# A change to a kernel

A Trainium2 kernel in Tile for eight cores. Each change is traced through the code before it is run; then its result is given, and at the end why.

## The inputs

From the reference program:

~~~python
kernel_name = 'mk_adj_ffn_d1_adj_r2_8495fe'
~~~

The reference program's inputs, by name, type and shape, before any split over the cores:

~~~text
x: bfloat16 [128, 128, 128]
adj: bfloat16 [128, 128, 128]
L0_gnn_Wq: bfloat16 [128, 128]
L0_gnn_bq: bfloat16 [128]
L0_gnn_Wk: bfloat16 [128, 128]
L0_gnn_bk: bfloat16 [128]
L0_gnn_Wv: bfloat16 [128, 128]
L0_gnn_bv: bfloat16 [128]
L0_gnn_Wo: bfloat16 [128, 128]
L0_gnn_bo: bfloat16 [128]
L0_ffn_Wr: bfloat16 [128, 8]
L0_ffn_W1s: bfloat16 [128, 512]
L0_ffn_b1s: bfloat16 [512]
L0_ffn_W2s: bfloat16 [512, 128]
L0_ffn_b2s: bfloat16 [128]
L0_ffn_W1p: bfloat16 [8, 128, 512]
L0_ffn_b1p: bfloat16 [8, 512]
L0_ffn_W2p: bfloat16 [8, 512, 128]
L0_ffn_b2p: bfloat16 [8, 128]
~~~

## The kernel

This version passes the check below.

~~~python
from concourse import mybir
import concourse.bass as bass
F32 = mybir.dt.float32
BF16 = mybir.dt.bfloat16
I32 = mybir.dt.int32
U32 = mybir.dt.uint32
ALU = mybir.AluOpType
ACTF = mybir.ActivationFunctionType
AX = mybir.AxisListType
NEG = -9000000000000000.0
NG = 16
GRP = 4
NGRP = NG // GRP
SPG = 2
CAP = SPG * GRP * 128
NB = (2 * CAP + 8 * 127) // 128
NBP = (NB + 1) // 2
W = GRP * 128
def input_shard_spec():
    ax = ("core_a", "core_b", "hbm")
    return {"x": (ax, None, None), "adj": (ax, None, None)}
def bc(ap, shape):
    return ap.to_broadcast(shape)
def kernel(tc, ins, outs):
    nc = tc.nc
    out = outs[0]
    x, adj = ins["x"], ins["adj"]
    V, S, P, T, SY = nc.vector, nc.scalar, nc.gpsimd, nc.tensor, nc.sync
    with tc.sbuf_pool(name="const", bufs=1) as cp, tc.sbuf_pool(name="work", bufs=2) as wp, tc.psum_pool(
        name="ps", bufs=1
    ) as pp, tc.tile_pool(name="dram", bufs=1, space=bass.MemoryType.DRAM) as dp, tc.manual_schedule(
        engines={mybir.EngineType.Activation, mybir.EngineType.PE, mybir.EngineType.DVE}
    ):
        def big(shape, name):
            return pp.tile(shape, F32, name=name, tag="S", bufs=3)
        def small(shape, name, dt=F32):
            return pp.tile(shape, dt, name=name, tag="M", bufs=2)
        xa = [cp.tile([128, GRP, 128], BF16, name=f"xa{g}") for g in range(NGRP)]
        xr = [cp.tile([128, GRP, 128], BF16, name=f"xr{g}") for g in range(NGRP)]
        ad = [cp.tile([128, GRP, 128], BF16, name=f"ad{g}") for g in range(NGRP)]
        wqkv = cp.tile([128, 3, 128], BF16, name="wqkv")
        wo = cp.tile([128, 128], BF16, name="wo")
        brow = cp.tile([128, 128], BF16, name="brow")
        bcol = cp.tile([128, 3], BF16, name="bcol")
        wr = cp.tile([128, 8], BF16, name="wr")
        w1 = cp.tile([128, 9, 512], BF16, name="w1")
        w1f = cp.tile([128, 9, 512], BF16, name="w1f")
        w2 = cp.tile([128, 9, 4, 128], BF16, name="w2")
        b1 = cp.tile([1, 9, 512], BF16, name="b1")
        b2 = cp.tile([9, 128], BF16, name="b2")
        def gs(g):
            return slice(g * GRP, (g + 1) * GRP)
        def ld_x(g):
            SY.dma_start(out=xa[g][:], in_=x[gs(g), :, :].rearrange("g n d -> n g d"))
        def ld_adj(g):
            SY.dma_start(out=ad[g][:], in_=adj[gs(g), :, :].rearrange("g n d -> n g d"))
        def ld_xr(g):
            SY.dma_start(out=xr[g][:], in_=x[gs(g), :, :].rearrange("g (a j) d -> (g a) j d", j=GRP))
        ld_x(0)
        S.dma_start(out=wqkv[:, 0, :], in_=ins["L0_gnn_Wq"][:, :])
        S.dma_start(out=wqkv[:, 1, :], in_=ins["L0_gnn_Wk"][:, :])
        ld_adj(0)
        S.dma_start(out=bcol[:, 0:1], in_=ins["L0_gnn_bq"][:].unsqueeze(1))
        S.dma_start(out=bcol[:, 1:2], in_=ins["L0_gnn_bk"][:].unsqueeze(1))
        S.dma_start(out=wqkv[:, 2, :], in_=ins["L0_gnn_Wv"][:, :])
        S.dma_start(out=bcol[:, 2:3], in_=ins["L0_gnn_bv"][:].unsqueeze(1))
        ld_x(1)
        ld_adj(1)
        SY.dma_start(out=brow[:], in_=ins["L0_gnn_bo"][:].partition_broadcast(128))
        SY.dma_start(out=wo[:], in_=ins["L0_gnn_Wo"][:, :])
        SY.dma_start(out=wr[:], in_=ins["L0_ffn_Wr"][:, :])
        ld_xr(0)
        SY.dma_start(out=w1[:, 8, :], in_=ins["L0_ffn_W1s"][:, :])
        SY.dma_start(out=b1[:, 0:8, :], in_=ins["L0_ffn_b1p"][:, :].unsqueeze(0))
        SY.dma_start(out=b1[:, 8:9, :], in_=ins["L0_ffn_b1s"][:].unsqueeze(0).unsqueeze(0))
        SY.dma_start(out=b2[0:8, :], in_=ins["L0_ffn_b2p"][:, :])
        SY.dma_start(out=b2[8:9, :], in_=ins["L0_ffn_b2s"][:].unsqueeze(0))
        SY.dma_start(out=w1[:, 0:8, :], in_=ins["L0_ffn_W1p"][:, :, :].rearrange("e d f -> d e f"))
        ld_x(2)
        ld_xr(1)
        SY.dma_start(out=w2[:, 8, :, :], in_=ins["L0_ffn_W2s"][:, :].rearrange("(c f) d -> f c d", c=4))
        for e in range(8):
            SY.dma_start(out=w2[:, e, :, :], in_=ins["L0_ffn_W2p"][e, :, :].rearrange("(c f) d -> f c d", c=4))
        ld_adj(2)
        ld_x(3)
        ld_xr(2)
        ld_adj(3)
        ld_xr(3)
        fill = cp.tile([128, 512], BF16, name="fill")
        V.memset(fill[:], 0.0)
        ident = cp.tile([128, 128], BF16, name="ident")
        P.memset(ident[:], 1.0)
        P.affine_select(
            out=ident[:], in_=ident[:], pattern=[[-1, 128]], compare_op=ALU.is_equal, fill=0.0, base=0, channel_multiplier=1
        )
        mhalf = cp.tile([128, GRP, 1], F32, name="mhalf")
        P.memset(mhalf[:], -0.5)
        pi = cp.tile([128, 1], I32, name="pi")
        P.iota(pi[:], pattern=[[0, 1]], base=0, channel_multiplier=1)
        pv4 = cp.tile([128, 1], I32, name="pv4")
        V.tensor_scalar(pv4[:], pi[:], 4, 3, ALU.logical_shift_right, ALU.bitwise_and)
        hm = cp.tile([128, 4], F32, name="hm")
        for v in range(4):
            V.tensor_scalar(hm[:, v : v + 1], pv4[:], v, None, ALU.is_equal)
        bcf = cp.tile([128, 3], F32, name="bcf")
        io8 = cp.tile([128, GRP, 8], F32, name="io8")
        P.iota(io8[:], pattern=[[0, GRP], [1, 8]], base=0, channel_multiplier=0, allow_small_or_imprecise_dtypes=True)
        upper = cp.tile([128, 128], BF16, name="upper")
        P.memset(upper[:], 1.0)
        P.affine_select(
            out=upper[:], in_=upper[:], pattern=[[1, 128]], compare_op=ALU.is_gt, fill=0.0, base=0, channel_multiplier=-1
        )
        ecap = cp.tile([128, GRP, 8], F32, name="ecap")
        P.iota(ecap[:], pattern=[[0, GRP], [CAP, 8]], base=0, channel_multiplier=0, allow_small_or_imprecise_dtypes=True)
        lower8 = cp.tile([128, 8, 8], F32, name="lower8")
        P.memset(lower8[:], 1.0)
        P.affine_select(
            out=lower8[:], in_=lower8[:], pattern=[[1, 8], [-1, 8]], compare_op=ALU.is_ge, fill=0.0, base=0, channel_multiplier=0
        )
        iob = cp.tile([128, 2 * NBP, 8], F32, name="iob")
        P.iota(iob[:], pattern=[[1, 2 * NBP], [0, 8]], base=0, channel_multiplier=0, allow_small_or_imprecise_dtypes=True)
        zero = cp.tile([128, 512], BF16, name="zero")
        P.memset(zero[:], 0.0)
        xbuf = dp.tile([8 * CAP, 128], BF16, name="xbuf")
        ybuf = dp.tile([2 * NBP * 128, 128], BF16, name="ybuf")
        cen = cp.tile([128, 128], BF16, name="cen")
        V.tensor_scalar(cen[:], ident[:], -1.0 / 128, None, ALU.add)
        rinv = cp.tile([1, 128], BF16, name="rinv")
        V.memset(rinv[:], 1.0 / 128)
        ones = cp.tile([128, 128], BF16, name="ones")
        V.memset(ones[:], 1.0)
        x1 = [cp.tile([128, GRP, 128], F32, name=f"x1_{g}") for g in range(NGRP)]
        x2T = [cp.tile([128, W], BF16, name=f"x2T{g}") for g in range(NGRP)]
        gate = [cp.tile([128, GRP, 8], F32, name=f"gate{g}") for g in range(NGRP)]
        gT = [cp.tile([9, W], BF16, name=f"gT{g}") for g in range(NGRP)]
        wrs = cp.tile([128, 8], F32, name="wrs")
        vaug = [cp.tile([128, GRP, 8, 17], BF16, name=f"vaug{i}") for i in range(NGRP)]
        for v in vaug:
            P.memset(v[:, :, :, 16:17], 1.0)
        cbo = cp.tile([128, 128], F32, name="cbo")
        def ln_stats(src, tag, shift):
            st = wp.tile([128, GRP, 6], F32, name="lnst", tag=tag + "st")
            mv = wp.tile([128, GRP, 2], F32, name="lnmv", tag=tag + "mv")
            rs = wp.tile([128, GRP, 1], F32, name="lnrs", tag=tag + "rs")
            for j in range(GRP):
                V.bn_stats(st[:, j, :], src[:, j, :])
            for j in range(GRP):
                V.bn_aggr(mv[:, j, :], st[:, j, :])
            P.tensor_scalar(rs[:], mv[:, :, 1:2], 1e-5, None, ALU.add)
            P.tensor_tensor(rs[:], rs[:], mhalf[:], ALU.pow)
            if not shift:
                return mv, rs
            nb = wp.tile([128, GRP, 1], F32, name="lnnb", tag=tag + "nb")
            P.tensor_tensor(nb[:], mv[:, :, 0:1], rs[:], ALU.mult)
            P.tensor_scalar(nb[:], nb[:], -1.0, shift, ALU.mult, ALU.add)
            return rs, nb
        pre = {}
        def biases():
            V.tensor_copy(bcf[:, 1:3], bcol[:, 1:3])
            V.tensor_scalar(bcf[:, 0:1], bcol[:, 0:1], 0.25, None, ALU.mult)
        def outbias():
            pw = small([128, 128], "pbo")
            T.matmul(pw[:], lhsT=bc(bcol[:, 2:3], [128, 128]), rhs=wo[:], start=True, stop=True)
            V.tensor_tensor(cbo[:], pw[:], brow[:], ALU.add)
        def prologue(g):
            pre[g] = ln_stats(xa[g], "a", 0.0)
        def prologue1(g):
            mv, rs = pre[g]
            xn = wp.tile([128, GRP, 128], BF16, name="xn")
            for j in range(GRP):
                V.tensor_scalar(xn[:, j, :], xa[g][:, j, :], mv[:, j, 0:1], rs[:, j, :], ALU.subtract, ALU.mult)
            mb = wp.tile([128, GRP, 128], BF16, name="mb", bufs=3)
            V.tensor_scalar(mb[:], ad[g][:], 0.0, NEG, ALU.is_le, ALU.mult)
            if g == 0:
                biases()
            pre[g] = (xn, mb)
        def prologue2(g):
            xn, mb = pre[g]
            pt = small([128, GRP, 128], "pt", BF16)
            for j in range(GRP):
                T.transpose(pt[:, j, :], xn[:, j, :], ident[:])
            xT = wp.tile([128, W], BF16, name="xT")
            S.copy(xT[:], pt[:].rearrange("p a b -> p (a b)"))
            pre[g] = (xT, mb)
        def prologue3(g):
            xT, mb = pre[g]
            qb = wp.tile([128, W], BF16, name="qb")
            qT = wp.tile([128, GRP, 4, 128], BF16, name="qT", bufs=3)
            kT = wp.tile([128, W], BF16, name="kT", bufs=3)
            pq = small([128, W], "pq")
            T.matmul(pq[:], lhsT=wqkv[:, 0, :], rhs=xT[:], start=True, stop=True)
            S.activation(qb[:], pq[:], ACTF.Identity, bias=bcf[:, 0:1], scale=0.25)
            for v in range(4):
                (V if g < 2 else P).tensor_scalar(
                    qT[:, :, v, :], qb[:].rearrange("p (g n) -> p g n", g=GRP), hm[:, v : v + 1], None, ALU.mult
                )
            pre[g] = (xT, mb, qT, kT)
        def prologue4(g):
            xT, mb, qT, kT = pre[g]
            pk = small([128, W], "pk")
            T.matmul(pk[:], lhsT=wqkv[:, 1, :], rhs=xT[:], start=True, stop=True)
            S.activation(kT[:], pk[:], ACTF.Identity, bias=bcf[:, 1:2])
            pv = small([128, GRP, 128], "pv")
            for j in range(GRP):
                T.matmul(pv[:, j, :], lhsT=xT[:, j * 128 : (j + 1) * 128], rhs=wqkv[:, 2, :], start=True, stop=True)
            S.copy(vaug[g][:, :, :, 0:16], pv[:].rearrange("p g (h d) -> p g h d", h=8))
            pre[g] = (mb, qT, kT)
        aos = {}
        gr = {}
        def p1mask(n):
            g, a = divmod(n, GRP)
            mb = pre[g][0]
            s1 = big([128, 2, 4, 128], "s1")
            for i in range(2 if n % 2 == 0 else 0):
                T.matmul(
                    s1[:, i],
                    lhsT=ident[:],
                    rhs=bc(mb[:, a, :].unsqueeze(1), [128, 4, 128]),
                    start=True,
                    stop=False,
                    skip_group_check=True,
                )
            gr[n] = [s1]
        def p1scores(n):
            g, a = divmod(n, GRP)
            mb, qT, kT = pre[g]
            ns = slice(a * 128, a * 128 + 128)
            s1 = gr[n][0]
            for v in range(4):
                for i in range(2):
                    r = slice(64 * i, 64 * i + 64)
                    T.matmul(
                        s1[:, i, v, :],
                        lhsT=qT[r, a, v, :],
                        rhs=kT[r, ns],
                        start=n % 2 == 1,
                        stop=True,
                        skip_group_check=True,
                        tile_position=(64 * i, 0),
                    )
            nmb = wp.tile([128, 2, 4], BF16, name="nmb", bufs=4)
            if n % 2 == 0:
                V.tensor_reduce(nmb[:], s1[:], axis=AX.X, op=ALU.max, negate=True)
            else:
                dump = wp.tile([128, 2, 4, 128], BF16, name="dump")
                for i in range(2):
                    for v in range(4):
                        V.tensor_tensor_reduce(
                            dump[:, i, v, :],
                            s1[:, i, v, :],
                            mb[:, a, :],
                            -1.0,
                            3.0e38,
                            op0=ALU.add,
                            op1=ALU.min,
                            accum_out=nmb[:, i, v : v + 1],
                        )
            gr[n] = [nmb]
        def p2mask(n):
            g, a = divmod(n, GRP)
            mb = pre[g][0]
            s2 = big([128, 2, 4, 128], "s2")
            for i in range(2):
                T.matmul(
                    s2[:, i],
                    lhsT=mb[:, a, :],
                    rhs=bc(ident[:].unsqueeze(1), [128, 4, 128]),
                    start=True,
                    stop=False,
                    skip_group_check=True,
                )
            gr[n].append(s2)
        def p2scores(n):
            g, a = divmod(n, GRP)
            mb, qT, kT = pre[g]
            ns = slice(a * 128, a * 128 + 128)
            s2 = gr[n][1]
            for i in range(2):
                r = slice(64 * i, 64 * i + 64)
                T.matmul(
                    s2[:, i],
                    lhsT=kT[r, ns],
                    rhs=qT[r, a],
                    start=False,
                    stop=False,
                    skip_group_check=True,
                    tile_position=(64 * i, 0),
                )
        def p2max(n):
            nmb, s2 = gr[n]
            for i in range(2):
                for v in range(4):
                    T.matmul(
                        s2[:, i, v, :],
                        lhsT=bc(nmb[:, i, v : v + 1], [128, 128]),
                        rhs=ident[:],
                        start=False,
                        stop=True,
                        skip_group_check=True,
                    )
            pT = wp.tile([128, 8, 128], BF16, name="pT", bufs=3)
            S.activation(pT[:], s2[:].rearrange("p i v n -> p (i v) n"), ACTF.Exp)
            gr[n] = [pT]
        def values(n):
            g, a = divmod(n, GRP)
            if a == 0:
                aos[g] = wp.tile([128, GRP, 128], BF16, name="ao")
            ao = aos[g]
            pT = gr[n][0]
            po = small([128, 8, 17], "po")
            for h in range(8):
                T.matmul(po[:, h, :], lhsT=pT[:, h, :], rhs=vaug[g][:, a, h, :], start=True, stop=True)
            rc = wp.tile([128, 8, 1], F32, name="rc")
            V.reciprocal(rc[:], po[:, :, 16:17])
            V.tensor_tensor(
                ao[:, a, :].rearrange("p (h d) -> p h d", h=8), po[:, :, 0:16], bc(rc[:], [128, 8, 16]), ALU.mult
            )
        def tail1(g):
            ao = aos[g]
            xb = wp.tile([128, GRP, 128], F32, name="xb")
            P.tensor_tensor(xb[:], xr[g][:], bc(cbo[:].unsqueeze(1), [128, GRP, 128]), ALU.add)
            pt2 = small([128, GRP, 128], "pt2", BF16)
            for j in range(GRP):
                T.transpose(pt2[:, j, :], ao[:, j, :], ident[:])
            aoT = wp.tile([128, GRP, 32, 4], BF16, name="aoT")
            S.copy(aoT[:].rearrange("p g a j -> p (g a j)"), pt2[:].rearrange("p a b -> p (a b)"))
            aos[g] = aoT, xb
        def tail1b(g):
            aoT, xb = aos[g]
            px = small([128, GRP, 128], "px")
            for j in range(GRP):
                T.matmul(px[:, j, :], lhsT=aoT[:, :, :, j], rhs=wo[:], start=True, stop=True)
            V.tensor_tensor(x1[g][:], px[:], xb[:], ALU.add)
        def tail1c(g):
            aos[g] = ln_stats(x1[g], "b", 1.0)
        def tail1d(g):
            rs, nb = aos[g]
            x2 = wp.tile([128, GRP, 128], BF16, name="x2", bufs=3)
            x2s[g] = x2
            for j in range(GRP):
                V.tensor_scalar(x2[:, j, :], x1[g][:, j, :], rs[:, j, :], nb[:, j, :], ALU.mult, ALU.add)
            aos[g] = x2
        def tail2(g):
            x2 = aos[g]
            pt3 = small([128, GRP, 128], "pt3", BF16)
            for j in range(GRP):
                T.transpose(pt3[:, j, :], x2[:, j, :], ident[:])
            S.copy(x2T[g][:], pt3[:].rearrange("p a b -> p (a b)"))
        sent, wws, x2s, scatters = {}, {}, {}, []
        def ins_of(i):
            return getattr(i, "ins", i)
        def after(i, q):
            tc.add_manual_dep(
                ins_of(i),
                ins_of(q).name,
                mybir.DependencyInfo(mybir.DependencyClass.Sync, mybir.DependencyReason.DATA),
                reason="rows of the dispatch buffer",
            )
        def prefill():
            scatters.append(
                SY.dma_start(
                    out=xbuf[:, :].rearrange("(p a r) d -> p a (r d)", p=128, a=8 * CAP // 512),
                    in_=bc(zero[:].unsqueeze(1), [128, 8 * CAP // 512, 512]),
                )
            )
        def rank(g):
            oh, mk, ms = sent[g]
            pr = small([128, GRP, 8], "pr")
            for j in range(GRP):
                T.matmul(pr[:, j, :], lhsT=upper[:], rhs=mk[:, j, :], start=True, stop=False, skip_group_check=True)
                for q in range(j):
                    T.matmul(pr[:, j, :], lhsT=ones[:], rhs=mk[:, q, :], start=False, stop=False, skip_group_check=True)
                for h in range(g):
                    T.matmul(
                        pr[:, j, :], lhsT=ones[:], rhs=sent[h][2][:], start=False, stop=False, skip_group_check=True
                    )
                T.matmul(pr[:, j, :], lhsT=fill[:, 0:128], rhs=mk[:, j, :], start=False, stop=True, skip_group_check=True)
            rk = cp.tile([128, GRP, 8], F32, name=f"rk{g}")
            V.tensor_copy(rk[:], pr[:])
            sl = wp.tile([128, GRP, 8], F32, name="sl")
            V.tensor_tensor(sl[:], rk[:], ecap[:], ALU.add)
            sm = wp.tile([128, 2, GRP, 8], F32, name="slm")
            V.tensor_tensor(sm[:], oh[:], bc(sl[:].unsqueeze(1), [128, 2, GRP, 8]), ALU.mult)
            sf = wp.tile([128, 2, GRP], F32, name="slf")
            V.tensor_reduce(sf[:], sm[:], axis=AX.X, op=ALU.add)
            si = wp.tile([128, 2, GRP], I32, name="sli")
            V.tensor_copy(si[:], sf[:])
            m2 = wp.tile([128, 2, 8], BF16, name="m2")
            V.tensor_tensor(m2[:], mk[:, 0:2, :], mk[:, 2:4, :], ALU.add)
            V.tensor_tensor(ms[:], m2[:, 0, :], m2[:, 1, :], ALU.add)
            sent[g].append(rk)
            for c in range(2):
                for j in range(GRP):
                    i = P.indirect_dma_start(
                        out=xbuf[:, :],
                        out_offset=bass.IndirectOffsetOnAxis(ap=si[:, c, j : j + 1], axis=0),
                        in_=x2s[g][:, j, :],
                        in_offset=None,
                    )
                    for q in scatters[1:]:
                        tc.declare_no_dep(ins_of(i), ins_of(q), reason="every choice has a row of its own")
                    after(i, scatters[0])
                    scatters.append(i)
        tab = {}
        def blocks():
            pc = small([128, 8], "pc")
            for h in range(SPG):
                T.matmul(pc[:], lhsT=ones[:], rhs=sent[h][2][:], start=(h == 0), stop=(h == SPG - 1))
            ni = cp.tile([128, 8], I32, name="ni")
            V.tensor_copy(ni[:], pc[:])
            V.tensor_scalar(ni[:], ni[:], 127, None, ALU.add)
            V.tensor_scalar(ni[:], ni[:], 7, None, ALU.logical_shift_right)
            nf = cp.tile([128, 8], F32, name="nf")
            V.tensor_copy(nf[:], ni[:])
            tri = cp.tile([128, 8, 8], F32, name="tri")
            V.tensor_tensor(tri[:], lower8[:], bc(nf[:].unsqueeze(1), [128, 8, 8]), ALU.mult)
            inc = cp.tile([128, 8], F32, name="inc")
            V.tensor_reduce(inc[:], tri[:], axis=AX.X, op=ALU.add)
            le = cp.tile([128, 2 * NBP, 8], F32, name="le")
            V.tensor_tensor(le[:], bc(inc[:].unsqueeze(1), [128, 2 * NBP, 8]), iob[:], ALU.is_le)
            tf = cp.tile([128, 2, 2 * NBP], F32, name="tf")
            V.tensor_reduce(tf[:, 0, :], le[:], axis=AX.X, op=ALU.add)
            V.tensor_tensor(le[:], le[:], bc(nf[:].unsqueeze(1), [128, 2 * NBP, 8]), ALU.mult)
            V.tensor_reduce(tf[:, 1, :], le[:], axis=AX.X, op=ALU.add)
            V.tensor_scalar(tf[:, 0, :], tf[:, 0, :], 7.0, None, ALU.min)
            V.tensor_tensor(tf[:, 1, :], iob[:, :, 0], tf[:, 1, :], ALU.subtract)
            V.tensor_scalar(tf[:, 1, :], tf[:, 1, :], CAP / 128 - 1.0, 128.0, ALU.min, ALU.mult)
            t2 = cp.tile([128, 2 * NBP], F32, name="t2")
            V.tensor_scalar(t2[:], tf[:, 0, :], float(CAP), None, ALU.mult)
            V.tensor_tensor(tf[:, 1, :], tf[:, 1, :], t2[:], ALU.add)
            V.tensor_scalar(tf[:, 0, :], tf[:, 0, :], 512.0, None, ALU.mult)
            ti = cp.tile([128, 2, 2 * NBP], I32, name="ti")
            V.tensor_copy(ti[:], tf[:])
            tab["ti"] = ti
            tab["inc"] = inc, nf
        def places():
            inc, nf = tab["inc"]
            V.tensor_tensor(inc[:], inc[:], nf[:], ALU.subtract)
            V.tensor_scalar(inc[:], inc[:], 128.0, None, ALU.mult)
            tab["yi"] = []
            for g in range(SPG):
                oh, rk = sent[g][0], sent[g][3]
                V.tensor_tensor(rk[:], rk[:], bc(inc[:].unsqueeze(1), [128, GRP, 8]), ALU.add)
                sm = wp.tile([128, 2, GRP, 8], F32, name="slm")
                V.tensor_tensor(sm[:], oh[:], bc(rk[:].unsqueeze(1), [128, 2, GRP, 8]), ALU.mult)
                sf = wp.tile([128, 2, GRP], F32, name="slf")
                V.tensor_reduce(sf[:], sm[:], axis=AX.X, op=ALU.add)
                yi = cp.tile([128, 2, GRP], I32, name=f"yi{g}")
                V.tensor_copy(yi[:], sf[:])
                tab["yi"].append(yi)
        def regs(c, lo, hi, engine, top):
            if lo >= hi:
                return
            _, vals = nc.values_load_multi_w_load_instructions(
                tab["ti"][0:1, c, lo:hi],
                engines=[engine],
                min_val=0,
                max_val=top,
                skip_runtime_bounds_check_because="both come from a count clamped to the experts and their rows",
            )
            for i, v in enumerate(vals):
                tab[c, lo + i] = v
        xs_in = {}
        def fetch(p):
            if (2 * p) % 8 == 0:
                regs(1, 2 * p, min(2 * p + 8, 2 * NBP), mybir.EngineType.SP, 8 * CAP - 128)
            xi = wp.tile([128, 2, 128], BF16, name="xi", bufs=4)
            for h in range(2):
                i = SY.dma_start(out=xi[:, h, :], in_=xbuf[bass.ds(tab[1, 2 * p + h], 128), :])
                for q in scatters:
                    after(i, q)
            xs_in[p] = xi
        def pair1(p):
            if (2 * p) % 8 == 0:
                regs(0, 2 * p, min(2 * p + 8, 2 * NBP), mybir.EngineType.PE, 7 * 512)
            xi = xs_in[p]
            pb = small([128, 2, 128], "pb", BF16)
            for h in range(2):
                T.transpose(pb[:, h, :], xi[:, h, :], ident[:])
            xbT = wp.tile([128, 2, 128], BF16, name="xbT", bufs=2)
            V.tensor_copy(xbT[:], pb[:])
            xs_in[p] = xbT
        def pair2(p):
            xbT = xs_in[p]
            ph = big([128, 2, 4, 128], "phs")
            for h in range(2):
                for c in range(4):
                    T.matmul(
                        ph[:, h, c, :],
                        lhsT=w1f[:].rearrange("p e f -> p (e f)")[:, c * 128 :][:, bass.ds(tab[0, 2 * p + h], 128)],
                        rhs=xbT[:, h, :],
                        start=True,
                        stop=True,
                    )
            hb = wp.tile([128, 2, 4, 128], BF16, name="hb", bufs=3)
            S.activation(hb[:], ph[:], ACTF.Gelu)
            xs_in[p] = hb
        def pair3(p):
            hb = xs_in[p]
            py = small([128, 2, 128], "py")
            for h in range(2):
                for c in range(4):
                    T.matmul(
                        py[:, h, :],
                        lhsT=hb[:, h, c, :],
                        rhs=w2[:].rearrange("p e c d -> p (e c d)")[:, c * 128 :][:, bass.ds(tab[0, 2 * p + h], 128)],
                        start=(c == 0),
                        stop=(c == 3),
                        skip_group_check=True,
                    )
            yb = wp.tile([128, 2, 128], BF16, name="yb", bufs=3)
            V.tensor_copy(yb[:], py[:])
            SY.dma_start(out=ybuf[p * 256 : p * 256 + 256, :].rearrange("(h s) d -> s h d", h=2), in_=yb[:])
        def gather(g):
            yg = wp.tile([128, 2, GRP, 128], BF16, name="yg", bufs=SPG)
            for j in range(GRP):
                for c in range(2):
                    P.indirect_dma_start(
                        out=yg[:, c, j, :],
                        out_offset=None,
                        in_=ybuf[:, :],
                        in_offset=bass.IndirectOffsetOnAxis(ap=tab["yi"][g][:, c, j : j + 1], axis=0),
                    )
            sent[g] = yg
        def combine(g):
            yg, ww = sent[g], wws[g]
            dst = (x1[g], yos[g][:].rearrange("p (j d) -> p j d", j=GRP))
            for c in range(2):
                for j in range(GRP):
                    V.scalar_tensor_tensor(
                        dst[c][:, j, :], yg[:, c, j, :], ww[:, j, c : c + 1], x1[g][:, j, :], ALU.mult, ALU.add
                    )
        def tail3(g):
            pl = small([128, GRP, 8], "pl")
            for j in range(GRP):
                T.matmul(pl[:, j, :], lhsT=x2T[g][:, j * 128 : (j + 1) * 128], rhs=wr[:], start=True, stop=True)
            lg = wp.tile([128, GRP, 8], F32, name="lg")
            V.tensor_tensor(lg[:], pl[:], bc(wrs[:].unsqueeze(1), [128, GRP, 8]), ALU.subtract)
            t8 = wp.tile([128, GRP, 8], F32, name="t8")
            i8 = wp.tile([128, GRP, 8], U32, name="i8")
            for j in range(GRP):
                V.max(t8[:, j, :], lg[:, j, :])
            for j in range(GRP):
                V.max_index(i8[:, j, :], t8[:, j, :], lg[:, j, :])
            dl = wp.tile([128, GRP, 1], F32, name="dl")
            V.tensor_tensor(dl[:], t8[:, :, 0:1], t8[:, :, 1:2], ALU.subtract)
            th = wp.tile([128, GRP, 1], F32, name="th")
            S.activation(th[:], dl[:], ACTF.Tanh, scale=0.5)
            ib = wp.tile([128, GRP, 2], F32, name="ib")
            V.tensor_copy(ib[:], i8[:, :, 0:2])
            oh = wp.tile([128, 2, GRP, 8], F32, name="oh", bufs=NGRP)
            for c in range(2):
                V.tensor_tensor(oh[:, c], io8[:], bc(ib[:, :, c : c + 1], [128, GRP, 8]), ALU.is_equal)
            aos[g] = th, oh
            if g < SPG:
                mk = cp.tile([128, GRP, 8], BF16, name=f"mk{g}")
                V.tensor_tensor(mk[:], oh[:, 0], oh[:, 1], ALU.add)
                ms = cp.tile([128, 8], BF16, name=f"ms{g}")
                sent[g] = [oh, mk, ms]
        def tail3b(g):
            th, oh = aos[g]
            ww = wp.tile([128, GRP, 2], F32, name="ww", bufs=NGRP)
            V.tensor_scalar(ww[:, :, 0:1], th[:], 0.5, 0.5, ALU.mult, ALU.add)
            V.tensor_scalar(ww[:, :, 1:2], th[:], -0.5, 0.5, ALU.mult, ALU.add)
            wo2 = wp.tile([128, 2, GRP, 8], F32, name="wo2")
            for c in range(2):
                V.tensor_tensor(wo2[:, c], oh[:, c], bc(ww[:, :, c : c + 1], [128, GRP, 8]), ALU.mult)
            V.tensor_tensor(gate[g][:], wo2[:, 0], wo2[:, 1], ALU.add)
            wws[g] = ww
            P.memset(gT[g][:], 1.0)
            gb = wp.tile([128, GRP, 8], BF16, name="gb")
            V.tensor_copy(gb[:], gate[g][:])
            aos[g] = gb
        def tail4(g):
            gb = aos[g]
            pg = small([8, GRP, 128], "pg", BF16)
            for j in range(GRP):
                T.transpose(pg[:, j, :], gb[:, j, :], ident[:])
            V.tensor_copy(gT[g][0:8, :], pg[:].rearrange("p a b -> p (a b)"))
        def rsum():
            pw = small([128, 8], "pw")
            T.matmul(pw[:], lhsT=ones[:], rhs=wr[:], start=True, stop=True)
            V.tensor_copy(wrs[:], pw[:])
        def fold(e):
            pw = small([128, 512], "pw1")
            T.matmul(pw[:], lhsT=cen[:], rhs=w1[:, e, :], start=True, stop=False)
            T.matmul(pw[:], lhsT=rinv[:], rhs=b1[:, e, :], start=False, stop=True)
            S.copy(w1f[:, e, :], pw[:])
        def warm(n):
            pw = big([128, 2, 512], "warm")
            for i in range(n):
                T.matmul(pw[:, i % 2, :], lhsT=fill[:, 0:128], rhs=fill[:], start=True, stop=True)
        yos = [cp.tile([128, W], BF16, name=f"yo{g}") for g in range(NGRP)]
        hs = {}
        def ffn1(k):
            g, e = dense[k]
            h = wp.tile([128, 4, W], BF16, name="h", bufs=3)
            for c in range(2):
                ph = big([128, 2, W], "ph")
                for d in range(2):
                    f0 = (2 * c + d) * 128
                    T.matmul(ph[:, d, :], lhsT=w1f[:, e, f0 : f0 + 128], rhs=x2T[g][:], start=True, stop=True)
                S.activation(h[:, 2 * c : 2 * c + 2, :], ph[:], ACTF.Gelu)
            hs[k] = h
        def ffn2(k):
            g, e = dense[k]
            h, yo = hs[k], yos[g]
            po = small([128, GRP, 128], "pf")
            for j in range(GRP):
                for c in range(4):
                    T.matmul(
                        po[:, j, :],
                        lhsT=h[:, c, j * 128 : (j + 1) * 128],
                        rhs=w2[:, e, c, :],
                        start=(c == 0),
                        stop=(c == 3 and e != 8),
                        skip_group_check=True,
                    )
                if e == 8:
                    T.matmul(
                        po[:, j, :],
                        lhsT=gT[g][:, j * 128 : (j + 1) * 128],
                        rhs=b2[:],
                        start=False,
                        stop=True,
                        skip_group_check=True,
                    )
            xs = x1[g]
            if e == 8:
                V.tensor_tensor(xs[:], po[:], xs[:], ALU.add)
            else:
                dst = yo[:].rearrange("p (j d) -> p j d", j=GRP) if e == 7 else xs
                for j in range(GRP):
                    V.scalar_tensor_tensor(
                        dst[:, j, :], po[:, j, :], gate[g][:, j, e : e + 1], xs[:, j, :], ALU.mult, ALU.add
                    )
        def store(g):
            yo = yos[g]
            ev = cp.tile([128, 8, W], BF16, name=f"ev{g}")
            with tc.collective(replica_groups=[list(range(8))], shared_outs=[ev[:]], sems=1) as cc:
                (recv,) = cc.sems
                inc = cc.remote_dma_broadcast_einops(ev[:], yo[:], remote_sem=recv, repeat="R p f -> S p R f")
                cc.wait_inc(recv, inc, acquire=[ev[:]])
            SY.dma_start(
                out=out[:, :, :].rearrange("(r u) (a j) d -> u a r (j d)", r=8, j=GRP)[gs(g)].rearrange(
                    "u a r f -> (u a) r f"
                ),
                in_=ev[:],
            )
        TT = [tail1, tail1b, tail1c, tail1d, tail2, tail3, tail3b, tail4]
        Q = [prologue, prologue1, prologue2, prologue3, prologue4]
        extra = {i: [] for i in range(NG + 40)}
        for g in range(NGRP):
            for i, f in enumerate(TT):
                extra[4 * g + 5 + i].append((f, g))
        for g, start in ((2, 1), (3, 5)):
            for i, f in enumerate(Q):
                extra[start + i].append((f, g))
        extra[0] += [(prologue2, 1), (outbias,)]
        extra[1] += [(prologue3, 1)]
        extra[2] += [(prologue4, 1), (rsum,)]
        for i, e in zip((3, 4, 7, 8, 10, 11, 12, 14, 15), (8, 0, 1, 2, 3, 4, 5, 6, 7)):
            extra[i].append((fold, e))
        extra[2].append((prefill,))
        order = [0, 1, 2, 3, 8, 4, 5, 6, 7]
        dense = [(g, 8) for g in range(SPG)] + [(g, e) for g in range(SPG, NGRP) for e in order]
        for g in range(SPG):
            extra[4 * g + 11].append((rank, g))
        t0 = 4 * SPG + 8
        extra[t0].append((blocks,))
        for i in range(4):
            extra[t0 + 1].append((fetch, i))
        extra[t0 + 5].append((places,))
        t1 = 2 * (t0 + 2) + 1
        halves = {}
        for p in range(NBP + 3):
            st = halves.setdefault(t1 + p, [])
            if p >= 3:
                st.append((pair3, p - 3))
            if 1 <= p <= NBP:
                st.append((pair2, p - 1))
            if p < NBP:
                st.append((pair1, p))
                if p + 4 < NBP:
                    st.append((fetch, p + 4))
        t2 = (t1 + NBP + 3) // 2 + 1
        for g in range(SPG):
            extra[t2].append((gather, g))
            extra[t2 + 4 + 4 * g].append((combine, g))
            extra[t2 + 4 + 4 * g].append((store, g))
        warm(18)
        prologue(0)
        prologue(1)
        prologue1(0)
        prologue2(0)
        warm(4)
        prologue3(0)
        prologue4(0)
        prologue1(1)
        p1mask(0)
        p1scores(0)
        for n in range(NG):
            if n + 1 < NG:
                p1mask(n + 1)
            for f, *args in extra[n]:
                f(*args)
            p2mask(n)
            if n:
                values(n - 1)
            p2scores(n)
            if n + 1 < NG:
                p1scores(n + 1)
            p2max(n)
        for f, *args in extra[NG]:
            f(*args)
        values(NG - 1)
        for k in range(len(dense)):
            for f, *args in extra[NG + 1 + k]:
                f(*args)
            if k == 0:
                ffn1(0)
            if k + 1 < len(dense):
                ffn1(k + 1)
            for f, *args in halves.get(2 * (NG + 1 + k), []):
                f(*args)
            ffn2(k)
            for f, *args in halves.get(2 * (NG + 1 + k) + 1, []):
                f(*args)
            if dense[k][0] >= SPG and dense[k][1] == 7:
                store(dense[k][0])
~~~

## The check

Each version is built for the chip and then run in the instruction-level simulator with its race detector on. The run must end, and the outputs must be finite and agree with the reference within bounds. A version can fail by a data race, a semaphore race, a deadlock, NaN or inf, wrong values, a read of memory that it has not written, or a refusal by the build. The simulator fills memory that was never written with NaN and refuses most reads of bytes that still belong to an earlier tile. Tile gives a tile its slot at its first write; tiles of one tag take their slots in the order in which the code first writes them, while other ready work may be reordered; a deadlock over slots is found when the kernel is built. The race detector takes semaphore waits and drains, with what follows from them, as order. Queue order serves between TensorE's matmuls and transposes, except in the row-tile case below; on another engine it does not order a compute instruction's write after an earlier compute instruction's read, whatever the distance. It also counts as data races, when nothing orders them, two engines on one PSUM bank and 32-partition quadrant, reads included; two matmuls from different row tiles of one tiling mode into one bank and quadrant; and two Pool instructions in which different Q7 cores both read or both write the same 16 partitions, the cores being counted from each operand's start partition. A wait on an engine's compute instruction covers its earlier compute instructions. Most reads of SBUF or PSUM bytes last written under another tensor's name are refused, padding included.

## Change 1, to the kernel above

~~~diff
--- before.py
+++ after.py
@@ -663,7 +663,7 @@
             extra[i].append((fold, e))
         extra[2].append((prefill,))
         order = [0, 1, 2, 3, 8, 4, 5, 6, 7]
-        dense = [(g, 8) for g in range(SPG)] + [(g, e) for g in range(SPG, NGRP) for e in order]
+        dense = [(0, 8)] + [(2, e) for e in order] + [(1, 8)] + [(3, e) for e in order]
         for g in range(SPG):
             extra[4 * g + 11].append((rank, g))
         t0 = 4 * SPG + 8
@@ -671,10 +671,10 @@
         for i in range(4):
             extra[t0 + 1].append((fetch, i))
         extra[t0 + 5].append((places,))
-        t1 = 2 * (t0 + 2) + 1
+        t1 = 2 * (t0 + 2)
         halves = {}
         for p in range(NBP + 3):
-            st = halves.setdefault(t1 + p, [])
+            st = halves.setdefault(t1 + p // 2, [])
             if p >= 3:
                 st.append((pair3, p - 3))
             if 1 <= p <= NBP:
@@ -683,11 +683,11 @@
                 st.append((pair1, p))
                 if p + 4 < NBP:
                     st.append((fetch, p + 4))
-        t2 = (t1 + NBP + 3) // 2 + 1
+        t2 = (t1 + (NBP + 3) // 2) // 2 + 1
         for g in range(SPG):
             extra[t2].append((gather, g))
-            extra[t2 + 4 + 4 * g].append((combine, g))
-            extra[t2 + 4 + 4 * g].append((store, g))
+            extra[t2 + 5 + 5 * g].append((combine, g))
+            extra[t2 + 5 + 5 * g].append((store, g))
         warm(18)
         prologue(0)
         prologue(1)
~~~

### Trace

1. The hunks, in order.
 - `dense` is reordered to (0,8), then nine entries of group 2, then (1,8), then nine of group 3. It selects `x2T[g]`, `gate[g]`, `gT[g]`, `x1[g]`, `yos[g]`, and tags "S", "M" and `h`.
 - `t1` drops its `+ 1`.
 - `halves` is keyed by `t1 + p // 2`. This moves `fetch`, `pair1`, `pair2` and `pair3`, with `xi`, `xbT`, `hb`, `yb` and `ybuf`.
 - `t2` is recomputed, and `combine` and `store` move to `t2 + 5 + 5 * g`. This touches `yg`, `wws`, `x1`, `yos` and `ev`.

2. Constants: CAP = 2·4·128 = 1024; NB = (2048 + 1016)//128 = 23; NBP = 12; t0 = 16. t1 goes from 37 to 36. `dense` stays at 20 entries: k=0 is (0,8), k=1..9 are (2,0),(2,1),(2,2),(2,3),(2,8),(2,4),(2,5),(2,6),(2,7), k=10 is (1,8), and k=11..19 are group 3. `extra[NG + 1 + k]` therefore runs over indices 17..36.

3. Block pipeline. p runs 0..14, so the keys run from 36 to 36 + 7 = 43. Keys 36 and 37 belong to k=1, and 42 and 43 to k=4. Key 36 holds `pair1(0)`, `fetch(4)`, `pair2(0)`, `pair1(1)`, `fetch(5)`. Does `fetch(4)` take a slot of `xi` too early? The tag has 4 slots and fetches 0..3 fill them at index 17; `pair1(0)` reads slot 0 before `fetch(4)` in the code, so the slot frees. Middle key 39 has p=6 and p=7: `pair3(3)`, `pair2(5)`, `pair1(6)`, `fetch(10)`, `pair3(4)`, `pair2(6)`, `pair1(7)`, `fetch(11)`. Each stage finds `xs_in[p]` from the preceding stage. Key 43 has p=14 alone, `pair3(11)`. `hb` has 3 slots against at most two awaiting `pair3`. This closes.

4. Gather and combine. t2 = (36 + 15//2)//2 + 1 = 43//2 + 1 = 22. `pair3(11)` issues in k=4 (index 21), and the gathers start at k=5, index 22. `places` is at index 21, before them, and still finds the `sent[g]` lists. `combine(0)` and `store(0)` come at index 27, k=10; `combine(1)` and `store(1)` at index 32, k=15. Is group 1's dense term in `x1[1]` by then? `ffn2(10)` writes it at k=10, so yes. Both indices are at most 36, so both run.

5. Inputs of `ffn1` in the new order. `TT` places step i of group g at 4g + 5 + i. For g=2, `tail2` (i=4) is at index 17, `tail3` at 18, `tail3b` at 19 and `tail4` at 20. `ffn1(1)` = (2,0) is called in trip k=0 after extra[17], so `x2T[2]` is already written by `S.copy(x2T[g][:], ...)`. `w1f` expert 0 comes from `fold` at index 4. This operand is ready.

6. Is the gate ready for `ffn2(1)`? It is e=0, so the branch taken is `V.scalar_tensor_tensor(dst[:, j, :], po[:, j, :], gate[g][:, j, e : e + 1], ...)` and reads `gate[2][:, 0..3, 0:1]`. The only writer is `V.tensor_tensor(gate[g][:], wo2[:, 0], wo2[:, 1], ALU.add)` in `tail3b(2)`, at index 19, which is trip k=2. Trip k=1 runs extra[18] (`tail3(2)`), `ffn1(2)`, key 36, then `ffn2(1)`. The read thus precedes the first write in the code. Before the change, (2,0) was k=2, and extra[19] ran at the head of that same trip.

7. Could the scheduler or another writer cover this? `gate[2]` is a `const` tile with no memset and no DMA. The dependence is traced in code order, so the later `tail3b(2)` write becomes a write after this read, not a producer for it. DVE, which issues both, is also in the `manual_schedule` set. All four j reads meet bytes with no earlier write under that name, on every schedule.

8. The rest of group 2: `ffn2(2)` = (2,1) at k=2 follows extra[19], and `ffn2(5)` = (2,8) reads `gT[2]`, filled by `tail4(2)` at k=3. Group 3's `tail3b` is at index 23, k=6, and `tail4` at k=7, well before k=11. Only the (2,0) entry is early.

9. Weighing: the pipeline compression and the later combine hold up. The certain fault is the use of `gate[2]` one trip ahead of its first write. NaN in `x1[2]` would be the consequence if the read were let through, but the read itself comes first. The forecast is a failure by reading memory that was never written.

Verdict before the run: it reads memory that it has not written, or goes out of bounds (chance of passing: 3 in 100).

### Result

The version read memory that it had not written, or went out of bounds.

~~~text
concourse.bass_interp.WorkerFailure: Worker process crashed during simulation: 1 (exit code 1), 2 (exit code 1), 3 (exit code 1), 4 (exit code 1), 5 (exit code 1), 6 (exit code 1), 7 (exit code 1), 8 (exit code 1)
Worker 1 raised RuntimeError: Attempt to read data for sbuf tensor gate2_214 (id: 54) accessed memory that's uninitialized
(The other workers' errors are in this exception's `raised`, and on stderr.)
~~~

## Trying a fix

Step 6 found it: gate2_214 (id 54), reported by worker 1, is `gate[2]`, read by `ffn2(1)` one trip before `tail3b(2)`. The repair must put that write first; moving `tail3b(2)` to index 18 does so and keeps the new `dense` order.

~~~diff
--- before.py
+++ after.py
@@ -653,5 +653,5 @@
         for g in range(NGRP):
             for i, f in enumerate(TT):
-                extra[4 * g + 5 + i].append((f, g))
+                extra[4 * g + 5 + i - (g == SPG and f is tail3b)].append((f, g))
         for g, start in ((2, 1), (3, 5)):
             for i, f in enumerate(Q):
~~~

Index 18 now holds `tail3(2)` and then `tail3b(2)`, both before `ffn2(1)`, so every `gate[2]` column is written. `gb` still waits for `tail4(2)` at 20, with 2 slots and no `gb` between. No tile is added. DVE waits sooner for the Tanh result, which ACT already issued in code order, so no cycle arises. A fault hidden in the compressed block pipeline or the later collectives remains possible, though their internal order is unchanged. Chance of passing: 88 in 100.

The patched version passed the check.

The run confirms that computing `gate[2]` at index 18 is enough and that all the change's hunks pass together in the simulator; the patched version was not run on a chip. The patch cures the fault: every hunk stays, and only `tail3b(2)` leaves its old place, one trip earlier, right behind `tail3(2)` with its wait for the Tanh result. `gate[3]`, written at index 23 for k=11, needs no such move.

## Why change 1 failed

In straight code, with no run-time loop around the two, a tile has a producer only in a write that the code makes before the read; a write traced later is ordered behind the read. The rule comes from the code's order and the failing run. Before the change, two dense entries of groups 0 and 1 stood ahead of (2,0), just enough for extra[19].

On a chip the failing program would multiply the expert's output by whatever bytes the tile held, so group 2's result would be wrong there too (not run). The code settles this, since both instructions are on the Vector engine in that program order.

The trace in hindsight. The forecast was right, and step 6 decided it. The failing result settles step 7's question whether anything else fills the tile first.

Recounted: NB = 3064//128 = 23, NBP = 12, t0 = 16, t1 = 36, keys 36 to 43, t2 = 22, combines at indices 27 and 32, `tail3b(3)` at 23; all agree.

Step 8's claim that only (2,0) is early holds: (2,1) is at k=2, after extra[19]. The patched version keeps the new `dense`, the compressed `halves` and the moved `combine`, which bears out steps 3 and 4 in the simulator, `ffn2(10)` for (1,8) at k=10 included. Step 9's "later combine" is right only for the distance from the gathers, which grows from 4 and 8 to 5 and 10 indices; the combines themselves come earlier, at 27 and 32 in place of 31 and 35.

To carry over. When a work list consumed by loop position is reordered, compute for each moved entry the trip in which it now reads each per-group tile, here `gate[g]`, and compare it with the index at which the only writer is scheduled.
